# A change to a kernel

A Trainium2 kernel in raw Bass. Each change is traced through the code before it is run; then its result is given, and at the end why.

## The inputs

From the reference program:

~~~python
kernel_name = 'mk_conv_preact_d1_conv_nchw384_r2_1af4f1'
_drawn_inputs = setup_inputs
def setup_inputs(seed: int=0):
    np.random.seed(seed)
    _w = jnp.asarray
    def _rec_inputs():
        import jax
        import jax.numpy as jnp
        _gk = jax.random.key(seed)
        x = -0.0003483 + 1 * jax.random.normal(jax.random.fold_in(_gk, 1), (16, 192, 48, 48), jnp.float32)
        return x
    x = _rec_inputs()
    def _L0_conv_setup():
        import jax, jax.numpy as jnp
        import numpy as np
        EPS = 1e-12
        key = jax.random.key(seed)
        k1, k2, k3 = jax.random.split(key, 3)
        b, c, H, W = (16, 192, 48, 48)
        heads = 8
        x = jax.random.normal(k1, (b, c, H, W), dtype=jnp.float32)
        w_qkv = jax.random.normal(k2, (c, 3 * c), dtype=jnp.float32) / np.sqrt(c)
        temperature = jnp.ones((1, heads, 1, 1), dtype=jnp.float32)
        w_out = jax.random.normal(k3, (c, c), dtype=jnp.float32) / np.sqrt(c)
        b_out = jnp.zeros((c,), dtype=jnp.float32)
        return {'x': x, 'w_qkv': w_qkv, 'temperature': temperature, 'w_out': w_out, 'b_out': b_out}
    _L0_conv_all = _L0_conv_setup()
    _L0_conv_in = {k: v for k, v in _L0_conv_all.items() if k in ('w_qkv', 'temperature', 'w_out', 'b_out')}
    del _L0_conv_all
    return {'x': x, 'L0_conv_w_qkv': _L0_conv_in['w_qkv'], 'L0_conv_temperature': _L0_conv_in['temperature'], 'L0_conv_w_out': _L0_conv_in['w_out'], 'L0_conv_b_out': _L0_conv_in['b_out']}
def setup_inputs(seed=0):
    import zlib
    import numpy as np
    out = dict(_drawn_inputs(seed))
    spreads = {'L0_conv_temperature': (1.0, 0.2), 'L0_conv_b_out': (0.0, 0.1)}
    factors = {}
    for name, (base, spread) in spreads.items():
        noise = np.random.default_rng([zlib.crc32(name.encode()), seed]).standard_normal(out[name].shape)
        drawn = base * np.exp(spread * noise) if base else spread * noise
        out[name] = jnp.asarray(drawn.astype(out[name].dtype))
    for name, factor in factors.items():
        out[name] = (out[name] * factor).astype(out[name].dtype)
    return out
~~~

## The kernel

This version passes the check below. Parts that the changes do not touch are left out, as marked.

~~~python
from contextlib import ExitStack
import numpy as np
import concourse.bass as bass
from concourse import mybir
ALU = mybir.AluOpType
ACT = mybir.ActivationFunctionType
F32 = mybir.dt.float32
F16 = mybir.dt.float16
BF16 = mybir.dt.bfloat16
AX_X = mybir.AxisListType.X
P = 128
HEADS = 8
# ... lines 13 to 17 left out
RING = 4
LOAD_LAG = 2
AHEAD = 3
XN_RING = 3
# ... lines 22 to 24 left out
W_SCALE = 16.0
A_SCALE = 16.0
NORM_FACTOR = W_SCALE * X_SCALE ** 2
LOGIT_FACTOR = NORM_FACTOR / (W_SCALE ** 2 * X_SCALE ** 2)
M_EVAC = M_SCALE / (W_SCALE ** 2 * A_SCALE)
G_C, G_HL, G_B = 192, 256, 448
PE_A = {0: ["flip"], 8: ["v"], 11: ["m"]}
PE_B = {0: ["gram"], 2: ["sums"], 4: ["w0"], 6: ["w1"], 10: ["scores"], 12: ["squares"]}
ACT_A = {0: ["h6"], 1: ["x7"], 2: ["h7"], 3: ["x8"], 5: ["h8"], 6: ["exp"], 11: ["v"], 14: ["m"]}
ACT_B = ["x0", "x1", "x2", "t0", "t1", "t2", "h0", "h1", "p", "h2", 3, 4, 5, "x6"]
# ... lines 35 to 51 stand in the diff
LAST_ACT_B = ["t0", "t1", "t2", "p", "exp", "v"]
LAST_POOL_B = ["norms"]
LAST_VEC_A = {0: ["m0", "m1"]}
LAST_VEC_B = {0: ["gram"], 2: ["z"], 3: ["t0", "t1", "t2"], 4: ["lo"], 6: ["norms"], 9: ["spread"], 11: ["soft_in"], 13: ["soft_out"], 15: ["v"]}
SUMS_AT = next(n for n, what in PE_B.items() if "sums" in what)
def preact_attention(nc, x, w_qkv, temperature, w_out, b_out, ident, ident16, groups, headmask, out):
    B, C, H, W = x.shape
    N = H * W
    D = C // HEADS
    C1 = C - P
    PAIRS = B // 2
    SLOTS = N // P
    HC = C // 2
    NH = HEADS // 2
    GROUPS = 3
    GW = N // GROUPS
    BW = GW // 2
    TILE = 3 * N
    OUTS = [(t, g * GW + k * BW) for g in range(GROUPS) for t in (0, 2, 1) for k in (0, 1)]
    NO = len(OUTS)
    CHUNKS = [(t, g) for g in range(GROUPS) for t in (0, 2, 1)]
    NC_ = len(CHUNKS)
    NB = N // BW
    MINIS = [(t, s) for s in range(NB) for t in (0, 2, 1)]
    FIRST = [(t, g) for t in (1, 0, 2) for g in range(GROUPS)]
    WHOLE = 12
    HIGH_BY_VECTOR = (8, 11)
    BY_POOL = [k for k, (t, s) in enumerate(MINIS) if t == 0 or (t == 2 and s in POOL_SECONDS)]
    BY_VECTOR = [k for k in range(len(MINIS)) if k not in BY_POOL]
    assert (SLOTS + NO) % RING == 0 and NO % RING == SLOTS % RING
    assert C == 192 and GW % P == 0 and SLOTS % 6 == 0 and PAIRS % 2 == 0
    x_d = x.rearrange("b c h w -> b c (h w)")
    o_d = out.rearrange("b c h w -> b c (h w)")
    with ExitStack() as ctx:
        def sb(name, shape, dt=F32):
            return ctx.enter_context(nc.sbuf_tensor(name, shape, dt))
        def sem(name):
            return ctx.enter_context(nc.semaphore(name))
# ... lines 90 to 93 left out
        xn = sb("xn", [P, XN_RING, GW])
        tok = sb("tok", [P, TOK_RING, 2, 384], F16)
        w0 = sb("w0", [P, 3 * C])
        w1 = sb("w1", [P, 3 * C])
        wh0 = sb("wh0", [P, 2 * C], F16)
        wl0 = sb("wl0", [P, 2 * C], F16)
        wh1 = sb("wh1", [P, 2 * C], F16)
        wl1 = sb("wl1", [P, 2 * C], F16)
        wmh = sb("wmh", [P, 2, 2 * C], F16)
        wml = sb("wml", [P, 2, 2 * C], F16)
# ... lines 104 to 110 left out
        id32 = sb("id32", [P, P])
        wo = sb("wo", [HC, 2, C])
# ... lines 113 to 126 left out
        rb = sb("rb", [P, 2, 2, 3])
# ... lines 128 to 148 left out
        s_ps = ctx.enter_context(nc.psum_tensor("s_ps", [P, 2, 512], F32))
        u_ps = ctx.enter_context(nc.psum_tensor("u_ps", [P, RING, 512], F32))
        z_ps = s_ps[:, 1, 0:C].bitcast(F16)
        def slot_ps(j):
            return u_ps[:, j % RING, 0:384].bitcast(F16)
        def slot_words(j):
            return u_ps[:, j % RING, 0:384]
        def block_ps(n):
            return u_ps[:, (SLOTS + n) % RING, 0:BW]
        qk_ps = s_ps[0:HC, 1, 0:2 * C].rearrange("p (b j c) -> p b j c", b=2, j=2)
        def t_ps(k):
            return g_ps[:, k, 0:2 * C] if k < 2 else s_ps[:, 0, 0:2 * C]
        n_ps = s_ps[:, 0, 5 * HC:5 * HC + 8]
        lz = s_ps[0:HC, 0, 4 * HC:5 * HC].rearrange("p (a d) -> p a d", a=4)
        ez = s_ps[0:HC, 1, 4 * HC:5 * HC].rearrange("p (a d) -> p a d", a=4)
        am = s_ps[0:HC, 1, 0:4 * HC].rearrange("p (a g d) -> p a g d", a=4, g=NH)
        def sums_ps(first):
            return s_ps[:, 1, GN_COL:GN_COL + 18] if first else u_ps[:, (SLOTS + SUMS_AT + 3) % RING, GN_COL:GN_COL + 18]
# ... lines 167 to 174 left out
        bn_done = sem("bn_done")
        aggr = sem("aggr")
        stat = sem("stat")
        gn_mm = sem("gn_mm")
        gstep = sem("gstep")
# ... lines 180 to 185 stand in the diff
        xn0_vec = sem("xn0_vec")
        l0_vec = sem("l0_vec")
        high_ok = sem("high_ok")
# ... lines 189 to 194 stand in the diff
        tr_mm = sem("tr_mm")
        tok_a = sem("tok_a")
        gram_mm = sem("gram_mm")
        e_ok = sem("e_ok")
        gfull = sem("gfull")
# ... lines 200 to 229 left out
        STAT, GVAR, NORM, SOFT, ATTN = 6, 4, 2, 5, 6
# ... lines 231 to 234 left out
        def need(eng, s, value):
            if not isinstance(value, int) or value > 0:
# ... lines 237 to 243 left out
                assert self.n <= self.length
                if self.n < self.length:
                    self.eng.wait_ge(self.s, self.base + self.n)
        def xcol(q, t, c, n):
            return x_sb[:, bass.ds((q % NX) * TILE + t * N + c, n)]
# ... lines 249 to 257 stand in the diff
            def fixed(v):
                return v if isinstance(v, int) else sp.snap(v)
            def places(q):
                return [[fixed((q % NX) * TILE + t * N + g * GW) for t in range(3)] for g in range(GROUPS)]
            def images(q):
                return [fixed(2 * q + b) for b in (0, 1)]
            def ends(at, image, dram, t, c, n):
                rows = [(slice(0, P), slice(0, P), t // 2)] if t != 1 else \
                    [(slice(C1 * b, C1 * b + C1), slice(P, C), b) for b in (0, 1)]
                return [(x_sb[part, bass.ds(at[t], n)],
                         dram[bass.ds(image[b], 1), chan, c:c + n].rearrange("o c n -> (o c) n")) for part, chan, b in rows]
            def load(at, image, par, t, g):
                for chip, dram in ends(at[g], image, x_d, t, g * GW, GW):
                    sp.dma_start(chip, dram).then_inc(x_in[t][g][par], 16)
            def load_lower(g):
                chip, dram = ends(places(0)[g], images(0), x_d, 1, g * GW, GW)[0]
                sp.dma_start(chip, dram).then_inc(x_in[1][g][0], 16)
            def copy_parts(par, g):
                cols = slice(g * GW, g * GW + GW)
                for b in (0, 1):
                    for i, part in enumerate((h_sb, l_sb)):
                        sp.dma_start(hl[C1 * i:C1 * i + C1, b, cols], part[C1 * b:C1 * b + C1, par, 1, cols]
                                     ).then_inc(hl_in[g], 16)
            def step(p, par, more):
                at, image, done = places(p), images(p), [fixed((p + 1) * NO + 2 * k + 2) for k in range(NC_)]
                image_in = images(p + NX)
                halves = [fixed(p * NC_ + 3 * g + 3) for g in range(GROUPS)]
                landed = [fixed((p * GROUPS + g + 1) * (32 if t == 1 else 16)) for t, g in CHUNKS]
                for k in range(NC_ + LOAD_LAG):
                    if k < NC_:
                        t, g = CHUNKS[k]
                        sp.wait_ge(out_ok, done[k])
                        for chip, dram in ends(at[g], image, o_d, t, g * GW, GW):
                            sp.dma_start(dram, chip).then_inc(stored[t], 16)
                        if t == 1 and not (isinstance(p, int) and p + 1 == PAIRS):
                            sp.wait_ge(l_ok, halves[g])
                            copy_parts(1 - par, g)
                    if more and k >= LOAD_LAG:
                        t, g = CHUNKS[k - LOAD_LAG]
                        sp.wait_ge(stored[t], landed[k - LOAD_LAG])
                        load(at, image_in, 1 - par, t, g)
            for q in range(NX):
                if q == 1:
                    sp.dma_start(grp[:, :, :].rearrange("p a m -> p (a m)"), groups.bitcast(BF16)).then_inc(c_group, 16)
                    sp.dma_start(id16[:, :], ident16).then_inc(c_group, 16)
                    sp.dma_start(id32[:, :], ident).then_inc(c_group, 16)
                if q == 1:
                    sp.dma_start(w0[:, :], w_qkv[0:P, :]).then_inc(c_in, 16)
                    sp.dma_start(w1[0:C1, :], w_qkv[P:C, :]).then_inc(c_in, 16)
                    sp.dma_start(w1[C1:P, :], w_qkv[P:C, :]).then_inc(c_in, 16)
                    sp.dma_start(wo[:, :, :], w_out.rearrange("(j p) c -> p j c", j=2)).then_inc(c_in, 16)
                if q == 2:
                    sp.dma_start(mask[:, :], headmask).then_inc(c_small, 16)
                    with nc.allow_non_contiguous_dma(reason="biases and temperatures, once"):
                        sp.dma_start(bias[:, 0:1], b_out[0:P].rearrange("(p o) -> p o", o=1)).then_inc(c_small, 16)
                        sp.dma_start(bias[0:C1, 1:2], b_out[P:C].rearrange("(p o) -> p o", o=1)).then_inc(c_small, 16)
                        sp.dma_start(bias[C1:P, 1:2], b_out[P:C].rearrange("(p o) -> p o", o=1)).then_inc(c_small, 16)
# ... lines 315 to 318 left out
                for t, g in FIRST if q == 0 else CHUNKS:
# ... lines 320 to 323 left out
            for g in range(GROUPS):
                sp.wait_ge(l0_vec, sum(k < 6 * g + 6 for k in BY_VECTOR))
                copy_parts(0, g)
            for p in range(PAIRS):
                step(p, p % 2, p + NX < PAIRS)
            for t in range(3):
                sp.wait_ge(stored[t], PAIRS * GROUPS * (32 if t == 1 else 16))
        @block.gpsimd
        def _(pool):
            def first_split():
                pool.wait_ge(norm, NORM)
                for n, k in enumerate(BY_POOL):
                    t, part = MINIS[k]
                    cols, at = slice(part * BW, part * BW + BW), xn[:, n % XN_RING, 0:BW]
                    nc.gpsimd.tensor_scalar(at, xcol(0, t, part * BW, BW), rb[:, 0, 0, t:t + 1], rb[:, 0, 1, t:t + 1],
                                            ALU.mult, ALU.add).then_inc(xn0_pool, 1)
                    pool.wait_ge(xn0_pool, n + 1)
                    pool.wait_ge(h0_ok, high_count(k))
                    nc.gpsimd.tensor_tensor(l_sb[:, 0, t, cols], at, h_sb[:, 0, t, cols], ALU.subtract).then_inc(l0_pool, 1)
            def lows(terms, base, length):
                ch = Chain(pool, low_ok, base, length)
                for dst, src, hi, at in terms:
                    ch.then(nc.gpsimd.tensor_scalar(at, src, W_SCALE, None, ALU.mult))
# ... lines 347 to 358 stand in the diff
                                            ).then_inc(temp_ok, 1)
                    pool.wait_ge(temp_ok, 1 + b)
            def split(q, par, cs):
                for c in cs:
# ... lines 363 to 369 stand in the diff
                pool.wait_ge(var_ok, q + 1)
                nc.gpsimd.tensor_tensor(grs[:, :], gvar[:, :], minus_half[:, :].to_broadcast([P, 3]), ALU.pow
                                        ).then_inc(grs_ok, 1)
                pool.wait_ge(grs_ok, q + 1)
                need(pool, h_ok, (q - 2) * NC_)
                ch = Chain(pool, norm, q * NORM, NORM)
                ch.then(nc.gpsimd.tensor_scalar(rb[:, par, 0, :], grs[:, :], X_SCALE, None, ALU.mult))
                ch.then(nc.gpsimd.tensor_tensor(rb[:, par, 1, :], nmean[:, :], rb[:, par, 0, :], ALU.mult))
            def norm_power(q):
# ... lines 379 to 383 left out
                nc.gpsimd.tensor_tensor(rk[:, :], r8[:, 0:4], temp4[:, :], ALU.mult).then_inc(rk_ok, 1)
            def step(p, par=None, half=None):
                first = isinstance(p, int) and p < 0
                par = p % 2 if isinstance(p, int) else par
                if first:
# ... lines 389 to 391 left out
                more, norm_next = (not isinstance(p, int) or p + k < PAIRS for k in (1, 2))
                for what in hooks(p, FIRST_POOL_B, POOL_B, LAST_POOL_B, PAIRS - 2):
                    if isinstance(what, int):
                        if norm_next:
                            split(p + 2, par, [what])
                    elif what == "power":
                        if norm_next:
                            group_power(p + 2, par)
                    elif more:
# ... lines 401 to 404 left out
        def _(act):
            for g in range(GROUPS):
                act.dma_start(x_sb[C1:P, N + g * GW:N + g * GW + GW],
                              x_d[1:2, P:C, g * GW:g * GW + GW].rearrange("o c n -> (o c) n")).then_inc(x_in[1][g][0], 16)
            def chunk_value(q, par, c):
# ... lines 410 to 422 stand in the diff
                t, part = MINIS[k]
                cols = slice(part * BW, part * BW + (BW if k < WHOLE else GW))
                nc.scalar.activation(h_sb[:, 0, t, cols], xcol(0, t, cols.start, cols.stop - cols.start), ACT.Identity,
                                     bias=rb[:, 0, 1, t:t + 1], scale=rb[:, 0, 0, t:t + 1]).then_inc(h0_ok, 1)
            def high_constants():
                act.wait_ge(c_in, 64)
                act.wait_ge(fills, 1)
                qk = slice(0, 2 * C)
                nc.scalar.mul(wh0[:, :], w0[:, qk], W_SCALE)
                nc.scalar.mul(wh1[:, :], w1[:, qk], W_SCALE)
                for b in (0, 1):
                    r = slice(C1 * b, C1 * b + C1)
                    nc.scalar.mul(wmh[r, b, :], w1[r, qk], W_SCALE)
                nc.scalar.mul(woh[:, :, 0:C], wo[:, :, :], W_SCALE)
                nc.scalar.mul(woh[:, :, C:C + P], wo[:, :, 0:P], W_SCALE).then_inc(high_ok, 1)
            def split(q, par, what):
                t, g = CHUNKS[int(str(what)[-1])]
                if str(what)[0] != "x" and t == 0:
                    need(act, out_mm, (q - 2) * NO + (g + 1) * NO // GROUPS)
                if not isinstance(what, str) or what[0] == "x":
                    chunk_value(q, par, int(str(what)[-1]))
                if not isinstance(what, str) or what[0] == "h":
# ... lines 445 to 450 left out
            def exp(q):
                act.wait_ge(soft, (q + 1) * SOFT)
                nc.scalar.activation(ez[:, :, :], lz[:, :, :], ACT.Exp).then_inc(exp_ok, 1)
            def high_v(q):
                for b in (0, 1):
                    act.wait_ge(v_mm, 2 * q + b + 1)
                    nc.scalar.copy(vh[:, b, :], s_ps[0:HC, b, 0:2 * C]).then_inc(vh_ok, 1)
            def high_m(q):
                act.wait_ge(m_mm, 2 * q + 1)
                nc.scalar.mul(mh0[:, :, :].rearrange("p b c -> p (b c)"), s_ps[:, 0, 0:2 * C], M_EVAC).then_inc(mh_ok, 1)
                act.wait_ge(m_mm, 2 * q + 2)
                for b in (0, 1):
                    r = slice(C1 * b, C1 * b + C1)
                    ins = nc.scalar.mul(mh1[r, b, :], s_ps[r, 1, 0:C], M_EVAC)
                ins.then_inc(mh_ok, 1)
                act.wait_ge(mh_ok, 3 * q + 2)
                for b in (0, 1):
                    ins = nc.scalar.copy(mh1[C1 * (1 - b):C1 * (1 - b) + C1, b, :], mh1[C1 * b:C1 * b + C1, b, :])
# ... lines 469 to 477 left out
            def high_t(q, k):
                src = g_ps[:, k, :] if k < 2 else s_ps[:, 0, :]
# ... lines 480 to 486 left out
            small_steps = {"p": high_products, "t0": lambda q: high_t(q, 0), "t1": lambda q: high_t(q, 1), "t2": lambda q: high_t(q, 2),
                           "exp": exp, "v": high_v, "m": high_m}
            def of_chunk(what):
                return isinstance(what, int) or what[0] in "xh"
            def step(p, par=None, half=None):
                first = isinstance(p, int) and p < 0
                loop = not isinstance(p, int)
                par = p % 2 if not loop else par
                gram, small, norm_next = loop or p + 1 < PAIRS, not first, loop or p + 2 < PAIRS
                if first:
                    high_constants()
                    act.wait_ge(norm, NORM)
                    for k in range(6):
                        first_high(k)
# ... lines 501 to 507 stand in the diff
                            if gram:
                                split(p + 1, 1 - par, what)
                        elif small:
                            small_steps[what](p)
                if gram:
                    small_gram(p + 1)
                    high_gram(p + 1)
                for what in hooks(p, FIRST_ACT_B, ACT_B, LAST_ACT_B, PAIRS - 2):
# ... lines 516 to 518 left out
                    elif gram:
# ... lines 520 to 522 left out
        def _(dve):
            V = nc.vector
            V.memset(minus_half[:, :], -0.5).then_inc(out_ok, NO)
            V.memset(wl1[C1:P, :], 0.0)
            V.memset(pw16[:, :, :, 2 * C:], 0.0)
            ones = ((0, slice(0, P), 0), (1, slice(0, P), 1), (2, slice(0, C1), 0), (2, slice(C1, P), 1))
# ... lines 529 to 531 left out
            for z in (wmh, wml):
                V.memset(z[C1:P, 0, :], 0.0)
                V.memset(z[0:C1, 1, :], 0.0)
            V.memset(ml1[:, :, :], 0.0).then_inc(fills, 1)
            qk = slice(0, 2 * C)
            def copy_bias():
                dve.wait_ge(c_small, 16 * (4 + NH))
                V.tensor_copy(bias[:, 2:3], bias[:, 0:1])
            def out_weights():
                dve.wait_ge(high_ok, 1)
# ... lines 542 to 550 stand in the diff
                                       op0=ALU.mult, op1=ALU.subtract).then_inc(wv_ok, 1)
            def first_value(i):
                t, part = MINIS[BY_VECTOR[i]]
                need(dve, l0_vec, i - 1)
                V.tensor_scalar(s_ps[:, i % 2, 0:BW], xcol(0, t, part * BW, BW), rb[:, 0, 0, t:t + 1], rb[:, 0, 1, t:t + 1],
                                ALU.mult, ALU.add).then_inc(xn0_vec, 1)
            def first_low(i):
                t, part = MINIS[BY_VECTOR[i]]
                cols = slice(part * BW, part * BW + BW)
                dve.wait_ge(xn0_vec, i + 1)
                if BY_VECTOR[i] in HIGH_BY_VECTOR:
                    V.tensor_copy(h_sb[:, 0, t, cols], s_ps[:, i % 2, 0:BW]).then_inc(h0_vec, 1)
                    dve.wait_ge(h0_vec, HIGH_BY_VECTOR.index(BY_VECTOR[i]) + 1)
                else:
# ... lines 565 to 570 stand in the diff
                    dve.wait_ge(x_in[t][g][q % 2], (q // 2 + 1) * (32 if t == 1 else 16))
                part = 2 * g + i
                ins = V.bn_stats(bnst[:, t, 6 * part:6 * part + 6], xcol(q, t, part * BW, BW))
                if last is None and k % NB == NB - 1 or last:
                    ins.then_inc(bn_done, 1)
            def channel_stats(q):
# ... lines 577 to 582 left out
                ch.then(V.tensor_tensor(msq[:, :], mv[:, :, 0], mv[:, :, 0], ALU.mult))
                ch.then(V.tensor_tensor(mv[:, :, 1], mv[:, :, 1], msq[:, :], ALU.add))
                ch.then(V.tensor_copy(parts[:, 0, :, :], mv[:, :, :]))
                ch.then(V.tensor_tensor(res1[:, :, :], mv[:, :, :], parts[:, 0, :, :], ALU.subtract))
                ch.then(V.tensor_copy(parts[:, 1, :, :], res1[:, :, :]))
                ch.then(V.tensor_tensor(parts[:, 2, :, :], res1[:, :, :], parts[:, 1, :, :], ALU.subtract))
            def group_variance(q, first):
                dve.wait_ge(gn_mm, q + 1)
                ch = Chain(dve, gstep, q * GVAR, GVAR)
                ch.then(V.tensor_reduce(gsum[:, :, :],
                                        sums_ps(first).rearrange("p (t a s) -> p t s a", t=3, a=3),
                                        AX_X, ALU.add))
                ch.then(V.tensor_scalar(gsum[:, :, :], gsum[:, :, :], 1 / CG, None, ALU.mult))
                ch.then(V.tensor_tensor(gvar[:, :], gsum[:, :, 0], gsum[:, :, 0], ALU.mult))
                ch.then(V.tensor_tensor(gvar[:, :], gsum[:, :, 1], gvar[:, :], ALU.subtract))
                dve.wait_ge(gstep, (q + 1) * GVAR)
                V.tensor_scalar(nmean[:, :], gsum[:, :, 0], -1.0, None, ALU.mult)
                V.tensor_scalar(gvar[:, :], gvar[:, :], GN_EPS, GN_EPS, ALU.add, ALU.max).then_inc(var_ok, 1)
            def norms(q):
                dve.wait_ge(n_mm, q + 1)
                V.tensor_scalar(n8[:, :], n_ps[0:HC, :], NORM_EPS ** 2 * NORM_FACTOR, None, ALU.max).then_inc(diag, 1)
            def spread(q):
                dve.wait_ge(r8_ok, q + 1)
                dve.wait_ge(s_mm, q + 1)
                V.tensor_tensor(qk_s[:, :, :].rearrange("p (b j) c -> p b j c", b=2), qk_ps,
                                r8[:, 4:8].rearrange("p (b j) -> p b j", b=2).unsqueeze(3).to_broadcast([HC, 2, 2, HC]),
                                ALU.mult).then_inc(qk_ok, 1)
            def softmax_in(q):
# ... lines 611 to 613 left out
                ch.then(V.tensor_tensor(lg[:, :, :], s_ps[0:HC, 0, 0:4 * HC].rearrange("p (a c) -> p a c", a=4),
                                        mask[:, :].unsqueeze(1).to_broadcast([HC, 4, HC]), ALU.mult))
                ch.then(V.tensor_reduce(lz[:, :, :], lg[:, :, :].rearrange("p a (g d) -> p a d g", g=NH), AX_X, ALU.add))
                ch.then(V.tensor_tensor(lz[:, :, :], lz[:, :, :], rk[:, :].unsqueeze(2).to_broadcast([HC, 4, D]), ALU.mult))
                ch.then(V.tensor_reduce(mx[:, :], lz[:, :, :], AX_X, ALU.max))
                ch.then(V.tensor_tensor(lz[:, :, :], lz[:, :, :], mx[:, :].unsqueeze(2).to_broadcast([HC, 4, D]),
                                        ALU.subtract))
            def softmax_out(q):
                dve.wait_ge(exp_ok, q + 1)
                ch = Chain(dve, attn, q * ATTN, ATTN)
                ch.then(V.tensor_reduce(sm[:, :], ez[:, :, :], AX_X, ALU.add))
                ch.then(V.reciprocal(sm[:, :], sm[:, :]))
                ch.then(V.scalar_tensor_tensor(out=lz[:, :, :], in0=ez[:, :, :], scalar=A_SCALE,
                                               in1=sm[:, :].unsqueeze(2).to_broadcast([HC, 4, D]),
                                               op0=ALU.mult, op1=ALU.mult))
# ... lines 629 to 633 left out
            def low_v(q):
                for b in (0, 1):
                    dve.wait_ge(vh_ok, 2 * q + b + 1)
                    V.tensor_tensor(vl[:, b, :], s_ps[0:HC, b, 0:2 * C], vh[:, b, :], ALU.subtract).then_inc(vl_ok, 1)
            def lowm(dst, src, hi):
                return V.scalar_tensor_tensor(out=dst, in0=src, scalar=M_EVAC, in1=hi, op0=ALU.mult, op1=ALU.subtract)
            def low_m0(q):
                dve.wait_ge(mh_ok, 3 * q + 1)
                lowm(ml0[:, :, :].rearrange("p b c -> p (b c)"), s_ps[:, 0, 0:2 * C],
                     mh0[:, :, :].rearrange("p b c -> p (b c)")).then_inc(ml_ok, 1)
            def low_m1(q):
                dve.wait_ge(mh_ok, 3 * q + 2)
                l1 = ml1[:, :, :].rearrange("p t c -> p (t c)")
                lowm(l1[0:C1, 0:C], s_ps[0:C1, 1, 0:C], mh1[0:C1, 0, :])
                lowm(l1[C1:P, C:2 * C], s_ps[C1:P, 1, 0:C], mh1[C1:P, 1, :]).then_inc(ml_ok, 1)
            def low_gram(q):
                for b in (0, 1):
                    dve.wait_ge(gh_ok, 2 * q + b + 1)
                    V.tensor_tensor(q16[:, b, 1, :], g_ps[:, b, 0:256], q16[:, b, 0, :], ALU.subtract
# ... lines 653 to 656 left out
            def low_t(q, k):
                src = g_ps[:, k, :] if k < 2 else s_ps[:, 0, :]
                dve.wait_ge(th_ok, 3 * q + k + 1)
                V.tensor_tensor(tq[:, k, 1, :], src[:, 0:C], tq[:, k, 0, :], ALU.subtract).then_inc(tl_ok, 1)
                dve.wait_ge(tl_ok, 3 * q + k + 1)
                V.scalar_tensor_tensor(out=src[:, 0:2 * C], in0=src[:, 0:2 * C], scalar=W_SCALE, in1=(w1 if k == 2 else w0)[:, 0:2 * C],
                                       op0=ALU.mult, op1=ALU.mult).then_inc(pw_ok, 1)
            def low_products(q):
                for k in range(3):
                    dve.wait_ge(ph_ok, 3 * q + k + 1)
                    V.tensor_tensor(pw16[:, k, 1, 0:2 * C], t_ps(k), pw16[:, k, 0, 0:2 * C], ALU.subtract).then_inc(pl_ok, 1)
            def result(q, n):
                (t, c), w = OUTS[n], BW
                dve.wait_ge(out_mm, q * NO + n + 1)
                xs = xcol(q, t, c, w)
                V.scalar_tensor_tensor(out=xs, in0=block_ps(n), scalar=bias[:, t:t + 1], in1=xs,
                                       op0=ALU.add, op1=ALU.add).then_inc(out_ok, 1)
            small_steps = {"gram": low_gram, "z": z_copy, "t0": lambda q: low_t(q, 0), "t1": lambda q: low_t(q, 1),
                           "t2": lambda q: low_t(q, 2), "lo": low_products, "norms": norms, "spread": spread, "soft_in": softmax_in,
                           "soft_out": softmax_out, "v": low_v, "m0": low_m0, "m1": low_m1}
            def step(p):
                first, gram, small, norm_next = p < 0, p + 1 < PAIRS, p >= 0, p + 2 < PAIRS
                now = [(p + 2, k) for k in range(0 if first else BN_EARLY, 3 * NB)] if norm_next else []
                later = [(p + 3, k) for k in range(BN_EARLY)] if p + 3 < PAIRS else []
# ... lines 681 to 683 left out
                def norm_step(what):
                    if what == "var":
                        group_variance(p + 2, first)
                    else:
                        channel_stats(p + 2)
                if first:
                    order = [CHUNKS.index(chunk) * 2 + i for chunk in FIRST for i in (0, 1)]
                    for n, k in enumerate(order):
# ... lines 692 to 697 stand in the diff
                        first_value(i)
                        first_value(i + 1)
                        pieces(now, FIRST_BN[i // 2])
                        first_low(i)
                        first_low(i + 1)
                    copy_bias()
                for j in range(SLOTS):
                    for what in hooks(p, FIRST_VEC_A, VEC_A, LAST_VEC_A, PAIRS - 1).get(j, ()):
                        if what == "stats":
                            if norm_next:
# ... lines 708 to 715 stand in the diff
                assert not now
                for n in range(NO):
                    if small:
                        result(p, n)
                    for what in hooks(p, FIRST_VEC_B, VEC_B, LAST_VEC_B, PAIRS - 2).get(n, ()):
                        if what == "var":
                            if norm_next:
                                norm_step(what)
                        elif what == "bn":
# ... lines 725 to 730 stand in the diff
            for_pairs(dve, step)
        @block.tensor
        def _(pe):
            def mm(dst, lhs, rhs, start, stop=False):
# ... lines 735 to 745 stand in the diff
                if not first:
                    pe.wait_ge(out_ok, (q - 1) * NO + SUMS_AT)
                dst_ps = sums_ps(first)
                for dst, srcs in ((0, ((0, 0), (1, 4))), (1, ((1, 1), (0, 2), (2, 3))), (2, ((2, 0), (1, 5)))):
                    for k, (src, g) in enumerate(srcs):
                        last = mm(dst_ps[:, 6 * dst:6 * dst + 6], grp[:, g, :],
                                  parts[:, :, src, :], k == 0, k == len(srcs) - 1)
                last.then_inc(gn_mm, 1)
            def in_tok(q, j):
                pe.wait_ge(tok_a, q * SLOTS + j + 1)
            def transposes(q, par, j):
                if j < RING:
# ... lines 758 to 763 stand in the diff
                    pe.wait_ge(l0_pool, sum(k < upto for k in BY_POOL))
                    pe.wait_ge(l0_vec, sum(k < upto for k in BY_VECTOR))
                elif q > 0 and j * P % GW == 0:
                    pe.wait_ge(h_ok, (q - 1) * NC_ + 3 * (j * P // GW) + 3)
                    pe.wait_ge(l_ok, (q - 1) * NC_ + 3 * (j * P // GW) + 3)
                bank = slot_ps(j).rearrange("p (b n) -> p b n", b=2)
                px = slice(P * j, P * j + P)
# ... lines 771 to 773 left out
                nc.tensor.transpose(bank[:, :, P:P + C1], h_sb[:, par, 1, px], id16[:, :])
                nc.tensor.transpose(bank[:, :, P + C1:P + 2 * C1], l_sb[:, par, 1, px], id16[:, :]).then_inc(tr_mm, 1)
            def gram(q, j):
# ... lines 777 to 780 left out
                first, end = j == 0, j == SLOTS - 1
                for b in (0, 1):
                    s = tok[:, j % TOK_RING, b, :]
                    bank = g_ps[:, b, :]
                    mm(bank.rearrange("p (r c) -> p r c", r=2)[:, :, 0:C], s[:, 0:P], s[:, 0:384], first)
                    mm(bank[:, G_C:G_C + C1], s[:, P:256], s[:, P:C], False)
                    last = mm(bank[:, G_B:G_B + C1], s[:, 256:384], s[:, P:C], False)
                last.then_inc(gram_mm, 1)
            def finish_gram(q):
# ... lines 790 to 794 left out
                def corner(bank, e, end):
                    mm(bank[0:C1, G_C:G_C + C1], e[C1:P, 0:C1], id16[C1:P, C1:P], False)
                    return mm(bank[0:C1, G_C:G_C + C1], id16[C1:P, C1:P], e[C1:P, 0:C1], False, end)
                for b, parts_ in ((0, (wide, corner)), (1, (corner, wide))):
                    pe.wait_ge(e_ok, 2 * q + b + 1)
                    parts_[0](g_ps[:, b, :], e16[:, b, :], False)
                    parts_[1](g_ps[:, b, :], e16[:, b, :], True).then_inc(gfull, 1)
            def gram_weights(q, ready):
# ... lines 803 to 809 stand in the diff
                    pe.wait_ge(gl_ok, 2 * q + 2)
                else:
                    pe.wait_ge(z_ok, q + 1)
                for b in (0, 1):
                    dst = g_ps[:, b, 0:2 * C]
                    hi, lo = (q16[:, b, i, 0:P] for i in (0, 1))
                    if not ready:
                        mm(dst, hi, wh0[:, :], True)
                        mm(dst, hi, wl0[:, :], False)
                        mm(dst, lo, wh0[:, :], False)
                    else:
                        mm(dst, z[:, b, 0:P], wh1[:, :], False)
                        mm(dst, z[:, b, 0:P], wl1[:, :], False, True).then_inc(t_mm, 1)
                if not ready:
                    need(pe, ml_ok, 2 * q)
                for k in (range(3, 5) if ready else range(3)):
                    for b in (0, 1):
                        dst = s_ps[C1 * b:C1 * b + C1, 0, 0:2 * C]
                        hi, lo = (q16[:, b, i, P:C] for i in (0, 1))
                        lhs, rhs = ((hi, wh0), (hi, wl0), (lo, wh0), (z[:, b, P:C], wh1), (z[:, b, P:C], wl1))[k]
                        last = mm(dst, lhs, rhs[:, :], k == 0, k == 4)
                if ready:
                    last.then_inc(t_mm, 1)
# ... lines 833 to 835 left out
                corners = [(b, i, slice(C1 * i, C1 * i + C1)) for b in (0, 1) for i in (0, 1)]
                for b, i, rows in corners:
                    nc.tensor.transpose(z_ps[rows, C * b:C * b + P], q16[:, b, i, P:C], id16[:, :])
                for b, i, rows in corners:
                    last = nc.tensor.transpose(z_ps[rows, C * b + P:C * b + C], q16[0:C1, b, i, C:256], id16[0:C1, 0:C1])
                last.then_inc(z_mm, 1)
            def scores(q):
                pe.wait_ge(tl_ok, 3 * q + 3)
                if q == 0:
                    pe.wait_ge(low_ok, 8)
                for b in (0, 1):
                    for j in (0, 1):
                        qc = slice(HC * j, HC * j + HC)
                        kc = slice(C + HC * j, C + HC * j + HC)
                        terms = [(tq[:, b, 0, qc], wh0[:, kc]), (tq[:, b, 1, qc], wh0[:, kc]), (tq[:, b, 0, qc], wl0[:, kc]),
                                 (tq[:, 2, 0, qc], wmh[:, b, kc]), (tq[:, 2, 1, qc], wmh[:, b, kc]),
                                 (tq[:, 2, 0, qc], wml[:, b, kc])]
                        for k, (lhs, w) in enumerate(terms):
                            last = mm(qk_ps[:, b, j, :], lhs, w, k == 0, k == 5)
                last.then_inc(s_mm, 1)
            def squares(q):
                pe.wait_ge(pl_ok, 3 * q + 3)
                for a in range(4):
# ... lines 859 to 861 left out
                    for k, (lhs, one) in enumerate(terms):
                        last = mm(dst, lhs, one, k == 0, k == len(terms) - 1)
                last.then_inc(n_mm, 1)
            def flip(q):
                pe.wait_ge(qk_ok, q + 1)
                for a in range(4):
                    last = nc.tensor.transpose(s_ps[0:HC, 0, HC * a:HC * a + HC], qk_s[:, a, :], id32[0:HC, 0:HC])
                last.then_inc(flip_mm, 1)
            def attn_values(q):
                pe.wait_ge(attn, (q + 1) * ATTN)
                for b in (0, 1):
                    for j in (0, 1):
                        a_hi, a_lo = (ax[:, i, 2 * b + j, :, :].rearrange("p g d -> p (g d)") for i in (0, 1))
                        dst = s_ps[0:HC, b, C * j:C * j + C]
                        mm(dst, a_hi, wvh[:, j, :], True)
                        mm(dst, a_hi, wvl[:, j, :], False)
                        last = mm(dst, a_lo, wvh[:, j, :], False, True)
                    last.then_inc(v_mm, 1)
            def folded_weights(q):
# ... lines 881 to 883 left out
                for b in (0, 1):
                    for j in (0, 1):
                        c0 = C * j
                        dst = s_ps[:, 0, C * b:C * b + C]
                        mm(dst, vh[:, b, c0:c0 + P], woh[:, j, 0:C], j == 0)
                        mm(dst, vh[:, b, c0:c0 + P], wol[:, j, 0:C], False)
                        last = mm(dst, vl[:, b, c0:c0 + P], woh[:, j, 0:C], False, j == 1)
                last.then_inc(m_mm, 1)
                for j in (0, 1):
                    for k in range(3):
                        for b in (0, 1):
                            v, wo = ((vh, woh), (vh, wol), (vl, woh))[k]
                            last = mm(s_ps[C1 * b:C1 * b + C1, 1, 0:C], v[:, b, C * j + P:C * j + C],
                                      wo[:, j, P * b:P * b + C], j == 0 and k == 0, j == 1 and k == 2)
                last.then_inc(m_mm, 1)
            def result(q, par, n, sums):
# ... lines 900 to 903 left out
                if n >= RING:
                    pe.wait_ge(out_ok, (q + 1) * NO + n - RING + 1)
                elif isinstance(q, int) and q == PAIRS - 1:
                    pe.wait_ge(out_ok, q * NO + NO - RING + (n + SLOTS) % RING + 1)
                if sums:
# ... lines 909 to 913 left out
                if t != 1:
# ... lines 915 to 917 left out
                    mm(dst, mh1[:, b, C1 * b:C1 * b + P], hl[:, b, c:c + w], False)
                    mm(dst, ml0[:, b, 0:P], h[:, t, :], False)
                    mm(dst, ml1[:, t, :], h[:, 1, :], False, True).then_inc(out_mm, 1)
                else:
# ... lines 922 to 924 left out
                    for b in (0, 1):
                        mm(dst[C1 * b:C1 * b + C1, :], mh1[:, b, P - P * b:C - P * b], hl[:, b, c:c + w], not whole_first)
                    for k, (m, a) in enumerate(((mh0, h), (mh0, l), (ml0, h))):
                        for b in (0, 1):
                            last = mm(dst[C1 * b:C1 * b + C1, :], m[:, b, P:C], a[:, 2 * b, :], False,
                                      whole_first and k == 2)
                    if not whole_first:
                        last = mm(dst, ml1[:, 1, :], h[:, 1, :], False, True)
                    last.then_inc(out_mm, 1)
            small_steps = {"gram": finish_gram, "w0": lambda q: gram_weights(q, False),
                           "w1": lambda q: gram_weights(q, True), "scores": scores, "squares": squares, "flip": flip,
                           "v": attn_values, "m": folded_weights}
            def step(p, par=None, half=None):
                first = isinstance(p, int) and p < 0
                loop = not isinstance(p, int)
                par = p % 2 if not loop else par
# ... lines 941 to 946 stand in the diff
                        transposes(p + 1, 1 - par, j)
                for j in range(SLOTS):
                    if more:
# ... lines 950 to 961 stand in the diff
                    pe.wait_ge(fills, 1)
                for n in range(NO):
                    if small:
                        result(p, par, n, norm_next and n == SUMS_AT + 3)
                    for what in hooks(p, FIRST_PE_B, PE_B, LAST_PE_B, PAIRS - 2).get(n, ()):
                        if what == "sums":
                            if norm_next:
                                group_sums(p + 2, first)
                        elif more:
                            small_steps[what](p + 1)
            for_pairs(pe, step)
def constants():
    C, C1 = 192, 64
    channel = [np.arange(P), P + np.arange(P) % C1, np.arange(P)]
    image = [np.zeros(P, int), np.arange(P) // C1, np.ones(P, int)]
# ... lines 977 to 1005 left out
~~~

## The check

Each version is built for the chip and then run in the instruction-level simulator with its race detector on. The run must end, and the outputs must be finite and agree with the reference within bounds. A version can fail by a data race, a semaphore race, a deadlock, NaN or inf, wrong values, a read of memory that it has not written, or a refusal by the build. The simulator fills memory that was never written with NaN and refuses most reads of bytes that still belong to an earlier tile.

## Change 1, to the kernel above

~~~diff
--- before.py
+++ after.py
@@ -35,17 +35,20 @@
 POOL_B = ["power", 0, 1, 2, 3, "norms", 4, 5, 6, 7, 8]
 VEC_A = {0: ["soft_in"], 3: ["soft_out"], 7: ["v"], 11: ["m0"], 13: ["m1"], 17: ["stats"]}
 VEC_B = {0: ["gram"], 2: ["var"], 4: ["z"], 6: ["t0", "t1", "t2"], 9: ["lo"], 12: ["norms"], 17: ["spread", "bn", "bn", "bn", "bn"]}
-FIRST_PE_A = {14: ["wv"]}
-FIRST_PE_B = {0: ["gram", "sums"], 2: ["w0"], 7: ["w1", "scores", "squares"]}
+FIRST_PE_A = {17: ["sums"]}
+FIRST_PE_B = {0: ["gram"], 2: ["w0"], 7: ["w1", "scores", "squares"]}
 FIRST_ACT_A = {1: [6, 7], 2: [9], 3: [10], 4: [12], 5: [13], 6: [14]}
-FIRST_ACT_B = [0, "x1", "t0", "t1", "t2", "h1", "x2", "p", "h2", 3, 4, 5, "x6"]
-FIRST_POOL_B = ["power", 0, 1, 2, 3, "norms", 4, 5, 6, 7, 8]
-FIRST_VEC_A = {17: ["bn"] * 7 + ["stats", "wv"]}
-FIRST_VEC_B = {0: ["gram", "var", "z", "wo", "t0", "t1"], 1: ["t2", "bn", "bn", "lo", "norms", "bn", "bn", "spread"]}
+FIRST_ACT_B = ["h0", "h1", "h2", "x3", "t0", "t1", "t2", "h3", "p", "x4", "h4", "x5"]
+FIRST_POOL_B = ["power", 0, 1, 2, 3, 4, 5, "norms", 6, 7, 8]
+FIRST_VEC_A = {17: ["bn"] * 7 + ["stats"]}
+FIRST_VEC_B = {0: ["var", "gram", "wm", "v0", "v1", "v2", "z", "t0", "t1"],
+               1: ["t2", "lo", "bn", "bn", "norms", "wo", "spread", "bn", "bn"]}
 FIRST_BN = (0, 2, 2, 2, 1)
 BN_A = {1: 2, 5: 4, 9: 6, 11: 2}
 BN_EARLY = 4
 POOL_SECONDS = (3, 5)
+SECOND_PE_A = {5: ["flip"], 12: ["v"], 15: ["m"]}
+SECOND_ACT_A = {0: ["h5"], 1: ["x6"], 2: ["h6"], 3: ["x7"], 4: ["h7"], 5: ["x8"], 6: ["h8"], 8: ["exp"], 14: ["v"], 17: ["m"]}
 LAST_PE_A = {0: ["m"]}
 LAST_PE_B = {0: ["gram"], 2: ["w0"], 3: ["w1"], 6: ["scores"], 7: ["squares"], 11: ["flip"], 16: ["v"]}
 LAST_ACT_A = {0: ["m"]}
@@ -180,6 +183,7 @@
         norm = sem("norm")
         h_ok = sem("h_ok")
         xn_ok = sem("xn_ok")
+        xn1_vec = sem("xn1_vec")
         h0_ok = sem("h0_ok")
         xn0_pool = sem("xn0_pool")
         l0_pool = sem("l0_pool")
@@ -189,6 +193,7 @@
         low_ok = sem("low_ok")
         temp_ok = sem("temp_ok")
         wo_ok = sem("wo_ok")
+        wm_ok = sem("wm_ok")
         h0_vec = sem("h0_vec")
         wv_ok = sem("wv_ok")
         l_ok = sem("l_ok")
@@ -249,9 +254,10 @@
         def for_pairs(eng, step):
             for p in range(-1, PAIRS):
                 step(p)
-        def hooks(p, first, usual, last, last_step):
-            at_end = isinstance(p, int) and p == last_step
-            return first if isinstance(p, int) and p < 0 else last if at_end else usual
+        def hooks(p, first, usual, last, last_step, second=None):
+            if p == 0 and second:
+                return second
+            return first if p < 0 else last if p == last_step else usual
         block = ctx.enter_context(nc.Block())
         @block.sync
         def _(sp):
@@ -347,12 +353,10 @@
                     ch.then(nc.gpsimd.tensor_tensor(dst, at, hi, ALU.subtract))
             def low_constants():
                 pool.wait_ge(high_ok, 1)
-                qk, upper, lower = slice(0, 2 * C), slice(0, C1), slice(C1, P)
+                qk, upper = slice(0, 2 * C), slice(0, C1)
                 lows(((wl0[:, :], w0[:, qk], wh0[:, :], xn[:, 0, 0:2 * C]),
-                      (wl1[upper, :], w1[upper, qk], wh1[upper, :], xn[upper, 1, 0:2 * C]),
-                      (wml[upper, 0, :], w1[upper, qk], wmh[upper, 0, :], xn[upper, 2, 0:2 * C]),
-                      (wml[lower, 1, :], w1[lower, qk], wmh[lower, 1, :], xn[lower, 0, 0:2 * C])), 0, 8)
-                pool.wait_ge(low_ok, 8)
+                      (wl1[upper, :], w1[upper, qk], wh1[upper, :], xn[upper, 1, 0:2 * C])), 0, 4)
+                pool.wait_ge(low_ok, 4)
                 pool.wait_ge(c_small, 16 * (4 + NH))
                 for b in (0, 1):
                     nc.gpsimd.tensor_scalar(temp4[:, 2 * b:2 * b + 2], tmp2[:, :], LOGIT_FACTOR, None, ALU.mult
@@ -363,7 +367,10 @@
                     t, g = CHUNKS[c]
                     cols = slice(g * GW, g * GW + GW)
                     pool.wait_ge(h_ok, (q - 1) * NC_ + c + 1)
-                    pool.wait_ge(xn_ok, (q - 1) * NC_ + c + 1)
+                    if q == 1 and c < XN_RING:
+                        pool.wait_ge(xn1_vec, c + 1)
+                    else:
+                        pool.wait_ge(xn_ok, (q - 1) * NC_ + c + 1 - XN_RING)
                     nc.gpsimd.tensor_tensor(l_sb[:, par, t, cols], xn[:, c % XN_RING, :], h_sb[:, par, t, cols],
                                             ALU.subtract).then_inc(l_ok, 1)
             def group_power(q, par):
@@ -410,13 +417,13 @@
                 t, g = CHUNKS[c]
                 if c == 0:
                     act.wait_ge(norm, (q + 1) * NORM)
-                if q == 1 and c < XN_RING:
-                    act.wait_ge(low_ok, 8)
                 need(act, l_ok, (q - 1) * NC_ + c + 1 - XN_RING)
                 nc.scalar.activation(xn[:, c % XN_RING, :], xcol(q, t, g * GW, GW), ACT.Identity,
                                      bias=rb[:, par, 1, t:t + 1], scale=rb[:, par, 0, t:t + 1]).then_inc(xn_ok, 1)
             def chunk_high(q, par, c):
                 t, g = CHUNKS[c]
+                if q == 1 and c == 0:
+                    act.wait_ge(norm, 2 * NORM)
                 nc.scalar.activation(h_sb[:, par, t, g * GW:g * GW + GW], xcol(q, t, g * GW, GW), ACT.Identity,
                                      bias=rb[:, par, 1, t:t + 1], scale=rb[:, par, 0, t:t + 1]).then_inc(h_ok, 1)
             def first_high(k):
@@ -501,7 +508,7 @@
                 for j in range(SLOTS):
                     if gram:
                         to_tok(p + 1, j)
-                    for what in hooks(p, FIRST_ACT_A, ACT_A, LAST_ACT_A, PAIRS - 1).get(j, ()):
+                    for what in hooks(p, FIRST_ACT_A, ACT_A, LAST_ACT_A, PAIRS - 1, SECOND_ACT_A).get(j, ()):
                         if first:
                             first_high(what)
                         elif of_chunk(what):
@@ -542,9 +549,15 @@
                 for cols, n in ((slice(0, C), C), (slice(C, C + P), P)):
                     V.scalar_tensor_tensor(out=wol[:, :, cols], in0=wo[:, :, 0:n], scalar=W_SCALE, in1=woh[:, :, cols],
                                            op0=ALU.mult, op1=ALU.subtract).then_inc(wo_ok, 1)
+            def mixed_weights():
+                dve.wait_ge(high_ok, 1)
+                for b in (0, 1):
+                    r = slice(C1 * b, C1 * b + C1)
+                    V.scalar_tensor_tensor(out=wml[r, b, :], in0=w1[r, qk], scalar=W_SCALE, in1=wmh[r, b, :],
+                                           op0=ALU.mult, op1=ALU.subtract).then_inc(wm_ok, 1)
             def value_weights():
                 dve.wait_ge(wv_tr, 1)
-                wv_ps = s_ps[0:HC, 0, 0:2 * C].rearrange("p (j c) -> p j c", j=2)
+                wv_ps = u_ps[0:HC, RING - 1, 0:2 * C].rearrange("p (j c) -> p j c", j=2)
                 V.tensor_scalar(wvh[:, :, :], wv_ps, W_SCALE, None, ALU.mult).then_inc(wv_ok, 1)
                 dve.wait_ge(wv_ok, 1)
                 V.scalar_tensor_tensor(out=wvl[:, :, :], in0=wv_ps, scalar=W_SCALE, in1=wvh[:, :, :],
@@ -565,6 +578,13 @@
                     dve.wait_ge(h0_ok, high_count(BY_VECTOR[i]))
                 V.tensor_tensor(l_sb[:, 0, t, cols], s_ps[:, i % 2, 0:BW], h_sb[:, 0, t, cols], ALU.subtract
                                 ).then_inc(l0_vec, 1)
+            def second_value(c):
+                t, g = CHUNKS[c]
+                if c == 0:
+                    dve.wait_ge(norm, 2 * NORM)
+                    dve.wait_ge(low_ok, 4)
+                V.tensor_scalar(xn[:, c, :], xcol(1, t, g * GW, GW), rb[:, 1, 0, t:t + 1], rb[:, 1, 1, t:t + 1],
+                                ALU.mult, ALU.add).then_inc(xn1_vec, 1)
             def piece(q, k, last=None):
                 (t, g), i = CHUNKS[k // 2], k % 2
                 if i == 0:
@@ -692,6 +712,7 @@
                         piece(0, k, n % NB == NB - 1)
                     channel_stats(0)
                     group_variance(0, True)
+                    value_weights()
                     pieces(now, 4)
                     dve.wait_ge(norm, NORM)
                     for i in range(0, len(BY_VECTOR), 2):
@@ -708,8 +729,6 @@
                                 norm_step(what)
                         elif what == "bn":
                             pieces(now, 1)
-                        elif what == "wv":
-                            value_weights()
                         elif small:
                             small_steps[what](p)
                     pieces(now, 0 if first else BN_A.get(j, 0))
@@ -725,6 +744,10 @@
                             pieces(later, 1)
                         elif what == "wo":
                             out_weights()
+                        elif what == "wm":
+                            mixed_weights()
+                        elif what in ("v0", "v1", "v2"):
+                            second_value(int(what[1]))
                         elif gram:
                             small_steps[what](p + 1)
                 assert not later
@@ -735,11 +758,10 @@
                 return nc.tensor.matmul(dst, lhs, rhs, start=start, stop=stop, skip_group_check=True)
             def transpose_wv():
                 pe.wait_ge(c_in, 64)
-                pe.wait_ge(l0_vec, len(BY_VECTOR))
                 for j in (0, 1):
                     cols = slice(2 * C + HC * j, 2 * C + HC * j + HC)
-                    nc.tensor.transpose(s_ps[0:HC, 0, C * j:C * j + P], w0[:, cols], id32[:, :])
-                    last = nc.tensor.transpose(s_ps[0:HC, 0, C * j + P:C * j + C], w1[0:C1, cols], id32[0:C1, 0:C1])
+                    nc.tensor.transpose(u_ps[0:HC, RING - 1, C * j:C * j + P], w0[:, cols], id32[:, :])
+                    last = nc.tensor.transpose(u_ps[0:HC, RING - 1, C * j + P:C * j + C], w1[0:C1, cols], id32[0:C1, 0:C1])
                 last.then_inc(wv_tr, 1)
             def group_sums(q, first):
                 pe.wait_ge(stat, (q + 1) * STAT)
@@ -758,6 +780,8 @@
                     need(pe, out_ok, (q - 1) * NO + NO - RING + j + 1)
                 else:
                     in_tok(q, j - RING)
+                if q == 0 and j == RING - 1:
+                    pe.wait_ge(wv_ok, 2)
                 if q == 0 and j * P % BW == 0:
                     upto = 3 * (j * P // BW) + 3
                     pe.wait_ge(h0_ok, high_count(min(upto, 15) - 1 if upto > WHOLE else upto - 1))
@@ -803,7 +827,6 @@
                 z = z16
                 if q == 0:
                     if not ready:
-                        pe.wait_ge(wv_ok, 2)
                         pe.wait_ge(high_ok, 1)
                     pe.wait_ge(low_ok, 4 if ready else 2)
                 if not ready:
@@ -941,6 +964,7 @@
                 if first:
                     pe.wait_ge(c_group, 48)
                     group_sums(0, True)
+                    transpose_wv()
                 more, small, norm_next = loop or p + 1 < PAIRS, not first, loop or p + 2 < PAIRS
                 if more:
                     for j in range(AHEAD):
@@ -950,12 +974,10 @@
                         gram(p + 1, j)
                         if j + AHEAD < SLOTS:
                             transposes(p + 1, 1 - par, j + AHEAD)
-                    for what in hooks(p, FIRST_PE_A, PE_A, LAST_PE_A, PAIRS - 1).get(j, ()):
+                    for what in hooks(p, FIRST_PE_A, PE_A, LAST_PE_A, PAIRS - 1, SECOND_PE_A).get(j, ()):
                         if what == "sums":
                             if norm_next:
                                 group_sums(p + 2, first)
-                        elif what == "wv":
-                            transpose_wv()
                         elif small:
                             small_steps[what](p)
                 if first:
~~~

### Trace

1. Hunk list, in order.
- Tables: FIRST_* lists are rewritten and SECOND_PE_A / SECOND_ACT_A added. "sums" moves to slot 17 of the first A phase, "wv" leaves the tables, and "wm", "v0".."v2" appear.
- Semaphores: `xn1_vec` and `wm_ok` are new.
- `hooks`: takes `second`, used when `p == 0`.
- Pool `low_constants`: the two `wml` terms go; chain length 8 becomes 4, and the wait 8 becomes 4.
- Pool `split`: waits `xn1_vec` for q=1, c<3, otherwise `xn_ok` less XN_RING.
- ACT `chunk_value`: loses `low_ok, 8`. `chunk_high` gains a `norm` wait. ACT A hooks use SECOND_ACT_A.
- DVE: `mixed_weights` (writes `wml`, increments `wm_ok`), `second_value` (writes `xn`, increments `xn1_vec`), and `value_weights` moved to u_ps bank 3 and called after `group_variance(0, True)`.
- PE: `transpose_wv` writes u_ps bank 3 and runs after `group_sums(0, True)`. `transposes` waits `wv_ok, 2` at q=0, j=3. `gram_weights` drops `wv_ok`. PE A hooks use SECOND_PE_A.

2. Tables and hooks. For p=-1, "sums" at j=17 calls `group_sums(1, True)` into s_ps bank 1. It waits `stat, 2*STAT`, raised by the DVE's `channel_stats(1)` at FIRST_VEC_A 17, after every `first_low` in program order. Is bank 1 still in use by `first_value`? `channel_stats` depends on nothing after the sums, and PE's earlier `transposes` wait on `l0_vec` for the low parts. DVE reads the sums with `gn_mm >= 2` in "var", first in FIRST_VEC_B 0, before "gram" raises what the later bank-1 writers need. `z_ps` transposes wait on the low gram (`gl_ok`, 2), which DVE issues after "var". This closes.

3. wv in u_ps bank 3. Does anything else touch that bank first? PE issues `transpose_wv` before `transposes(0, .., j)`. The slot j=3 is the first token write into bank 3, and it carries `pe.wait_ge(wv_ok, 2)`. DVE increments `wv_ok` once after `wvh` and once after `wvl`, so both bank reads are finished at 2. The transposes need only `c_in, 64` and the identity (`c_group, 48`, waited just before). DVE blocks on `wv_tr`, which PE raises without DVE help beyond `stat`, already raised by `channel_stats(0)`. `group_variance` precedes it and needs `gn_mm`, which PE raises before `transpose_wv`. No cycle. Output partitions 0 to HC, at 384 fp32 words, fit one bank.

4. `xn` in the prologue. `second_value(c)` writes `xn[:, c, :]`, c = 0, 1, 2, after `norm, 2*NORM` and `low_ok, 4`. Pool's earlier users of `xn` are `first_split` and `lows`, the latter writing slots 0 and 1 and reading them. Could slot 2 still be read by the first split? The Chain on Pool follows it, and every Pool `first_split` product ends in `l0_pool`. What orders it on completion is the per-core Pool queue: the last `low_ok` increment comes from a later instruction on the same cores, and completion needs all eight. That closes it as far as the printed lines show. Operands are fp32 SBUF with [P,1] scalars, legal on VectorE.

5. Counts of `xn_ok` and `xn1_vec`. For q=1, ACT makes chunks 3 to 8: FIRST_ACT_B x3, x4, x5, and SECOND_ACT_A x6, x7, x8, so six increments. Pool c=3 waits `0 + 4 - 3 = 1`, c=8 waits 6. For q=2, c=0 waits 9+1-3 = 7, the seventh increment. ACT's x3 writes slot 0 after `l_ok >= 1`. x6 waits 4. The high parts run h0..h4 in the first list, h5..h8 in the second, so `h_ok` reaches 9 in order. h0 now precedes any x, and `chunk_high` waits `norm, 2*NORM` for it.

6. Pool order. FIRST_POOL_B places "norms" after chunk 5, and l5 needs h5, which ACT issues at p=0, j=0 after `to_tok(1, 0)`. PE must reach its p=0 `transposes(1, .., 0)`, which waits `out_ok >= 15` (the memset gives NO = 18) and `h_ok`, `l_ok` >= 3. Those come from chunks 0 to 2. So this loop needs PE to finish its p=-1 B phase, which includes "scores" and "squares". Whether those complete is the next question.

7. `low_ok`. Every increment printed is through `Chain(pool, low_ok, base, length)` inside `lows`, called from `low_constants`. Each term makes two chained instructions, a `tensor_scalar` and a `tensor_tensor`. Previously four terms gave 8. Now two terms give 4, and the call reads `0, 4`. The waits:
- Pool: `pool.wait_ge(low_ok, 4)`, met.
- DVE `second_value`: `low_ok, 4`, met.
- PE `gram_weights(0, ..)`: `4 if ready else 2`, met.
- ACT `chunk_value`: `low_ok, 8`, removed.
- PE `scores(0)`: the unchanged text is `if q == 0:` then `pe.wait_ge(low_ok, 8)`.

No hunk of the diff touches `scores`. The hunk at `gram_weights` stops before it and the next is in `step`. So `scores(0)` asks for 8 from a semaphore whose total is 4.

8. Can another increment lift it? `Chain` is built on other semaphores (`gstep`, `attn`, `norm`) in the printed lines. The left-out lines are unchanged and likely do not raise `low_ok`: an increment not ordered with the chain's would have made the earlier waits 2, 4 and 8 on a chain of base 0 and length 8 ambiguous. The DVE terms that replaced the Pool ones increment `wm_ok`, once per b, to 2. No printed line waits on `wm_ok` at all.

9. Effect. PE at p=-1, n=7 of FIRST_PE_B runs "w1", then "scores" with `p + 1 = 0`. It first passes `tl_ok, 3`, fed by the DVE's t0, t1, t2, then stops at `low_ok >= 8` for ever. `s_mm` and `n_mm` never rise, so DVE stops in "norms" and PE never reaches p=0. ACT stops on `to_tok(1, 0)`, and the sync engine on `out_ok`. The Trainium skill's page on debugging hangs names an unsatisfiable semaphore wait as a cause of a kernel-level hang.

10. Remaining: `mixed_weights` writes `wml` halves zeroed by the same DVE's earlier memsets only in the other rows (`z[C1:P, 0]` and `z[0:C1, 1]`), so bytes do not overlap. In0 and in1 share a start partition (0 or 64). Its reader `scores` would be ordered by `wm_ok`, but never starts.

11. Weighing: the other new accesses close on printed waits. The wait in `scores(0)` cannot be met on any schedule, and nothing printed earlier fails. The forecast is a hang in the first B phase on the tensor queue.

Verdict before the run: it deadlocks (chance of passing: 3 in 100).

### Result

The version deadlocked.

~~~text
DeadlockException: Deadlock detected!
simulate(): machine quiescent with 43 timeline(s) still parked — deadlock:
  core 0 I-117: parked on SemWait { wait: SyncWait { sync_type: semaphore, id: 185, ant_name: Some("out_ok"), wait_mode: sem_ge_imm, wait_value: Some(20), wait_reg: None }, receive_overhead_ns: 0 }
  core 0 I-1984: parked on SemWait { wait: SyncWait { sync_type: semaphore, id: 168, ant_name: Some("n_mm"), wait_mode: sem_ge_imm, wait_value: Some(1), wait_reg: None }, receive_overhead_ns: 7 }
  core 0 I-3407: parked on SemWait { wait: SyncWait { sync_type: semaphore, id: 144, ant_name: Some("low_ok"), wait_mode: sem_ge_imm, wait_value: Some(8), wait_reg: None }, receive_overhead_ns: 29 }
[cut]
~~~

## Trying a fix

Step 7 found this fault: I-3407's `low_ok` wait for 8 is the tensor queue's in `scores(0)`. I-1984's `n_mm` wait is `norms` downstream, and I-117's `out_ok` at 20 waits for results. The list is cut. The wait must count `mixed_weights`' two `wm_ok` increments.

~~~diff
--- before.py
+++ after.py
@@ -866,5 +866,5 @@
                 pe.wait_ge(tl_ok, 3 * q + 3)
                 if q == 0:
-                    pe.wait_ge(low_ok, 8)
+                    pe.wait_ge(wm_ok, 2)
                 for b in (0, 1):
                     for j in (0, 1):
~~~

`mixed_weights` raises `wm_ok` twice before "t0", so the wait can end and orders the reads of `wml`. `low_ok` at 4 already covers `wl0` on this queue, and `fills` the zero halves of `wml`. A second fault may lie in the first pair's new order: "spread" needs Pool's norms behind chunk 5, hence `h5` after `to_tok(1, 0)`. Recounted, that closes without "spread", unless a left-out wait adds an edge. Chance of passing: 88 in 100.

The patched version passed the check.

The run confirms that the parked wait was the only fault the check meets; the patched version was not run on a chip. The patch cures it: `scores(0)` now waits for the two writes of `wml` that it reads, and it gives up no part of the change. Adding `wm_ok` beside a `low_ok` wait lowered to 4 would also do, though `gram_weights` has already made that wait. The try's "must" is too strong: the `tl_ok` increments that `scores(0)` awaits come from Vector instructions behind `mixed_weights`, an order the kernel already trusts for `nmean` behind `var_ok`. Dropping the `low_ok` wait alone should therefore also end the hang; that was not run.

## Why change 1 failed

The deciding rule is that a wait above a semaphore's final total never returns; it comes from the code's arithmetic and the message. Before the change the Pool chain wrote both `wml` halves, so the one wait in `scores` both ended and ordered their reads. A chip would hang too (not run): the Trainium skill's page on debugging hangs lists unsatisfiable semaphore waits.

The trace in hindsight. The forecast was right, and by the real cause; steps 7 and 9 decided it. Step 8 had to infer that no left-out line raises `low_ok`; the parked wait on 8 shows that none lifted it to 8. Step 9's "ACT stops on `to_tok(1, 0)`" rests on lines left out, and the cut message does not show it.

Step 4 leaned on Pool's queue for slot 2, where printed waits give more: PE has waited for every `l0_pool` increment by j = 15, before `group_sums(1, True)`, and "var" waits for those sums before "v0" writes `xn`. The patched version keeps every other access that steps 2 to 6 closed, so its pass supports those closures in the simulator. Step 10's "would be ordered by `wm_ok`" is false of the change as written, since no printed line waits on it, as step 8 says; the repair adds that wait. Step 1's "FIRST_* lists are rewritten" does not hold for `FIRST_ACT_A` and `FIRST_BN`, which stay as they were.

To carry over. When part of a counted semaphore's work moves to another engine, recount the total and search every wait on it, unchanged functions included; a new semaphore that no line waits on may mark a reader whose wait was missed, so ask what else orders that reader.
